# A change to a kernel

A Trainium2 kernel in raw Bass. Each change is traced through the code before it is run; then its result is given, and at the end why.

## The inputs

From the reference program:

~~~python
kernel_name = 'mk_hybrid_d1_jaxref_r8_0aa94e'
~~~

The reference program's inputs, by name, type and shape:

~~~text
L0_attn_a_x: float32 [4, 512, 256]
L0_attn_a_wq_down: float32 [192, 256]
L0_attn_a_wq_up: float32 [2048, 192]
L0_attn_a_wq_rope: float32 [1024, 192]
L0_attn_a_q_norm_w: float32 [192]
L0_attn_a_wkv_down: float32 [64, 256]
L0_attn_a_kv_norm_w: float32 [64]
L0_attn_a_wkv_up: float32 [4096, 64]
L0_attn_a_wk_rope: float32 [64, 256]
L0_attn_a_wo: float32 [256, 2048]
L0_attn_b_W_in: float32 [256, 256]
L0_attn_b_W_out: float32 [256, 256]
L0_attn_b_log_A: float32 [32, 8]
L0_attn_b_W_dt: float32 [32, 256]
L0_attn_b_b_dt: float32 [32]
L0_ffn_lut: float32 [16]
L0_ffn_gate_idx: int32 [688, 256]
L0_ffn_up_idx: int32 [688, 256]
L0_ffn_down_idx: int32 [256, 688]
~~~

## The kernel

This version passes the check below. Parts that the changes do not touch are left out, as marked.

~~~python
import concourse.bass as bass
from concourse import mybir
from contextlib import ExitStack
F32 = mybir.dt.float32
F32R = mybir.dt.float32r
BF16 = mybir.dt.bfloat16
I32 = mybir.dt.int32
ALU = mybir.AluOpType
ACT = mybir.ActivationFunctionType
P = 128
BATCH, SEQ, DIM = 4, 512, 256
TB = SEQ // P
CK = DIM // P
HEADS, NOPE, ROPE, DV = 16, 128, 64, 128
QR, KR = 192, 64
QB = QR - P
DOWN = QR + KR + ROPE
G = 4
UNITS = TB * (HEADS // G)
BLOCKS = (HEADS // G) * TB * (TB + 1) // 2
INTER = 688
FT = INTER // P
TAIL = INTER - FT * P
UP0 = 64
GT = 2 * FT + 1
GW = 2 * FT * P + UP0 + TAIL
LUT = 16
SM_SCALE = float(NOPE + ROPE) ** -0.5
LN_EPS, RMS_EPS = 1e-5, 1e-6
BIG = 1e30
# ... lines 31 to 36 stand in the diff
    return n // (HEADS // G)
def blocks_before(n):
    if n < 0:
        return blocks_before(UNITS + n) - blocks_before(UNITS)
    return sum(tile_of(m) + 1 for m in range(n))
def on_dve(n, h):
    return tile_of(n % UNITS) == TB - 1 and h == G - 1
def by_dve(n, k=0):
    whole, rest = divmod(n, UNITS)
    in_batch = [on_dve(m, h) for m in range(UNITS) for h in range(G)]
    return whole * sum(in_batch) + sum(in_batch[:G * rest + k])
def by_act(n, k=0):
    return G * n + k - by_dve(n, k)
def step_of(b, nb, step, n, *k):
    if 0 <= n < UNITS:
        step(b, n, *k)
    elif n >= UNITS and nb is not None:
        step(nb, n - UNITS, *k)
def ahead(s, b, nb):
    u, m = (s, b + 1) if s < UNITS + 4 else (s - UNITS, BATCH + 1 if nb is None else nb + 1)
    return (u, m) if m <= BATCH else (-1, None)
def token_count(b, k):
    return 1 + 14 * b + k - 4 * (b - (k == 0)) if b else 1 + k
def free_after(e, sem, count):
    if not (isinstance(count, int) and count <= 0):
        e.wait_ge(sem, count)
class Arena:
    def __init__(self, nc, start, size):
        self.nc, self.at, self.end = nc, start, start + size
    def __call__(self, name, shape, dt):
        n = 2 if dt == BF16 else 4
        for s in shape[1:]:
            n *= s
        t = self.nc.alloc_sbuf_tensor_at(name, shape, dt, offset=self.at)
        self.at += (n + 31) // 32 * 32
        assert self.at <= self.end, (name, self.at, self.end)
        return t
def build(nc, x_in, wq_down, wq_up, wq_rope, q_norm_w, wkv_down, kv_norm_w, wkv_up, wk_rope, wo,
          w_in, w_out, log_a, w_dt, b_dt, lut_in, gate_idx, up_idx, down_idx,
          c_ident, c_mask, c_cos, c_sin, out):
    ctx = ExitStack()
    with ctx:
# ... lines 79 to 82 left out
        w_gu = keep("w_gu", [P, GT, DIM], F32)
        w_dn = keep("w_dn", [P, CK * INTER], F32)
        raw_gu = nc.alloc_sbuf_tensor_at("raw_gu", [P, GT, DIM], I32, offset=keep.at - 4 * (GT * DIM + CK * INTER))
        raw_dn = nc.alloc_sbuf_tensor_at("raw_dn", [P, CK, INTER], I32, offset=keep.at - 4 * CK * INTER)
# ... lines 87 to 91 left out
        cos2 = keep("cos2", [P, TB, ROPE], F32)
        sin2 = keep("sin2", [P, TB, ROPE], F32)
        mask = keep("mask", [P, TB * P], F32)
        ident = keep("ident", [P, P], F32)
        lut = keep("lut", [P, LUT], F32)
        qn_a = keep("qn_a", [P, 1], F32)
        qn_b = keep("qn_b", [P, 1], F32)
        kvn = keep("kvn", [P, KR], F32)
# ... lines 100 to 111 left out
        AT_COLS = BATCH * TB
# ... lines 113 to 128 left out
        wa_hi = r1("wa_hi", [P, HEADS, 2, KR], F32R)
        wa_lo = r1("wa_lo", [P, HEADS, 2, KR], F32R)
        wb_hi = r1("wb_hi", [P, HEADS, 2, KR], F32R)
        wb_lo = r1("wb_lo", [P, HEADS, 2, KR], F32R)
# ... lines 133 to 149 left out
        k_rot = r2("k_rot", [P, TB, ROPE], F32)
# ... lines 151 to 155 left out
        v_hl = r2("v_hl", [P, 2, TB, 2, KR], F32R)
        prep_at = r2.at
        q_tok = r2("q_tok", [P, 2, G, P], F32)
        q_rot = r2("q_rot", [P, G, ROPE], F32)
# ... lines 160 to 162 left out
        late_at = r2.at
        pt_hi = r2("pt_hi", [P, 2, G, P], F32R)
        pt_lo = r2("pt_lo", [P, 2, G, P], F32R)
        o_a = r2("o_a", [P, 2, G, P], F32R)
        o_b = r2("o_b", [P, 2, G, P], F32R)
        r2f = Arena(nc, r2_at, r2_size)
        st_hi = r2f("st_hi", [P, CK, SEQ], F32R)
        st_lo = r2f("st_lo", [P, CK, SEQ], F32R)
        silu = r2f("silu", [P, 2, SEQ], F32)
        h_f = r2f("h_f", [P, 2, SEQ], F32)
        xp = r2f("xp", [P, CK, SEQ], F32)
        sp = r2f("sp", [P, CK, SEQ], F32)
        dts = r2f("dts", [P, CK, SEQ], F32)
        decay = r2f("decay", [P, CK, SEQ], F32)
        ys = r2f("ys", [P, CK, SEQ], F32)
        y_hi = r2f("y_hi", [P, CK, SEQ], F32R)
        y_lo = r2f("y_lo", [P, CK, SEQ], F32R)
        wdt_t = r2f("wdt_t", [P, CK, DIM], F32)
        ssm_nat = nc.alloc_sbuf_tensor_at("ssm_nat", [P, 3, CK, DIM], F32, offset=r2_at)
        r2p = Arena(nc, prep_at, late_at - prep_at)
        dn_nat = r2p("dn_nat", [P, 5, DIM], F32)
        wqr = r2p("wqr", [P, HEADS // 2, QR + QB], F32)
        wkn = r2p("wkn", [P, HEADS, KR], F32)
        wv2 = nc.alloc_sbuf_tensor_at("wv2", [P, HEADS, 2, KR], F32, offset=late_at - 4 * G * SEQ)
        wo_t = nc.alloc_sbuf_tensor_at("wo_t", [P, HEADS, DIM], F32, offset=late_at)
        GC = GT * DIM // 8
        hot = nc.alloc_sbuf_tensor_at("hot", [P, GC], F32, offset=lut_at)
        total = nc.alloc_sbuf_tensor_at("total", [P, GC], F32, offset=lut_at + 4 * GC)
        GU_CHUNKS, DN_CHUNKS = GT * DIM // GC, -(-CK * INTER // GC)
        bank = [nc.alloc_psum_tensor(f"bank{i}", [P, 512], F32) for i in range(8)]
        def sem(name):
            return ctx.enter_context(nc.semaphore(name))
        x_in_s = [sem(f"x_in{b}") for b in range(BATCH)]
        const_in, bias_in, ident_in, tables_in = sem("const_in"), sem("bias_in"), sem("ident_in"), sem("tables_in")
        dnat_in, ssm_in, wkn_in, wv_in, wqr_in, wo_in = (
            sem(n) for n in ("dnat_in", "ssm_in", "wkn_in", "wv_in", "wqr_in", "wo_in"))
        wqu_in = [sem(f"wqu_in{k}") for k in range(2)]
        gu_in, dn_in = sem("gu_in"), sem("dn_in")
        consts = sem("consts")
        pads = sem("pads")
        a_exp, a_ready = sem("a_exp"), sem("a_ready")
# ... lines 204 to 209 stand in the diff
        at_bn, at_agg, at_ref = sem("at_bn"), sem("at_agg"), sem("at_ref")
        at_root = sem("at_root")
        wo_b_in = sem("wo_b_in")
        xt_mm, xt_hi_s, xt_lo_s = sem("xt_mm"), sem("xt_hi_s"), sem("xt_lo_s")
        dp_mm, dp_cp, sq, rms_ref, tok = (
            sem(n) for n in ("dp_mm", "dp_cp", "sq", "rms_ref", "tok"))
        tok_q = sem("tok_q")
        at_mm, at_hi, at_lo = sem("at_mm"), sem("at_hi"), sem("at_lo")
        qa_mm, qa_cp, q_rope = sem("qa_mm"), sem("qa_cp"), sem("q_rope")
        qt_mm, qt_hi_s, qt_lo_s = sem("qt_mm"), sem("qt_hi_s"), sem("qt_lo_s")
        s_mm, s_max, s_exp = sem("s_mm"), sem("s_max"), sem("s_exp")
        recip_s, norm_a, norm_d = sem("recip_s"), sem("norm_a"), sem("norm_d")
        pt_mm, pt_hi_s, pt_lo_s, pv_mm = sem("pt_mm"), sem("pt_hi_s"), sem("pt_lo_s"), sem("pv_mm")
        o_hi_s, o_lo_s, y_mm = sem("o_hi_s"), sem("o_lo_s"), sem("y_mm")
        o_dup = [sem(f"o_dup{k}") for k in range(2)]
        x_add, f_add, s_add = sem("x_add"), sem("f_add"), sem("s_add")
        gu_mm, silu_s, hf_s, hhi_s, hlo_s, dn_mm = (
            sem(n) for n in ("gu_mm", "silu_s", "hf_s", "hhi_s", "hlo_s", "dn_mm"))
        xp_mm, xp_cp, dt_mm, so_mm = sem("xp_mm"), sem("xp_cp"), sem("dt_mm"), sem("so_mm")
        sp_act, sp_relu, dt_sum, dec_s, scan_s = (
            sem(n) for n in ("sp_act", "sp_relu", "dt_sum", "dec_s", "scan_s"))
        y_hi_s, y_lo_s = sem("y_hi_s"), sem("y_lo_s")
        stored = sem("stored")
        block = ctx.enter_context(nc.Block())
        def t_down(c):
            def pe(e, o):
                for r, rows in ((0, P), (1, P), (2, ROPE)):
                    last = nc.tensor.transpose(o[:, r * P:r * P + rows], dn_nat[0:rows, r, c * P:(c + 1) * P],
                                               ident[0:rows, 0:rows])
                return last
            def act(e, o):
                return nc.scalar.copy(down_hi[:, c, :], o[:, 0:DOWN])
            def dve(e, o):
                return nc.vector.tensor_tensor(down_lo[:, c, :], o[:, 0:DOWN], down_hi[:, c, :], ALU.subtract)
            return pe, act, dve
        def split_scaled(o, hi, lo, s):
            def act(e, b):
                return nc.scalar.activation(hi, o(b), ACT.Copy, scale=s[:, 0:1])
            def dve(e, b):
                return nc.vector.scalar_tensor_tensor(out=lo, in0=o(b), scalar=s[:, 0:1],
                                                      in1=hi, op0=ALU.mult, op1=ALU.subtract)
            return act, dve
        def t_nope(part, k):
            hs = slice(8 * k, 8 * k + 8)
            hi, lo, s = ((wa_hi, wa_lo, qn_a), (wb_hi, wb_lo, qn_b))[part]
            def pe(e, o):
                for j in range(8):
                    last = nc.tensor.matmul(o[:, j * KR:(j + 1) * KR], wqu[:, 8 * k + j, part * P:(part + 1) * P],
                                            wkn[:, 8 * k + j, :], start=True, stop=True)
                return last
            return (pe, *split_scaled(lambda b: b[:, :].rearrange("p (h r) -> p h r", h=8),
                                      hi[:, hs, 0, :], lo[:, hs, 0, :], s))
        def t_rope(part, k):
# ... lines 263 to 312 left out
        def t_dt_in():
# ... lines 314 to 319 left out
            _, act, dve = t_ssm(1)
            return pe, act, dve
        def t_vo(k):
# ... lines 323 to 330 left out
            def dve(e, o):
                return nc.vector.tensor_tensor(wo_b[0:KR, 2 * k:2 * k + 2, :],
                                               o[0:KR, :].rearrange("p (h n) -> p h n", h=2),
                                               wo_a[0:KR, 2 * k:2 * k + 2, :], ALU.subtract)
            return pe, act, dve
        def t_gu(c, k):
            lo_t, hi_t = 4 * k, min(4 * k + 4, GT)
            c0, c1 = lo_t * P, min(hi_t * P, GW)
            def pe(e, o):
                for t in range(lo_t, hi_t):
                    n = min(P, GW - t * P)
                    last = nc.tensor.transpose(o[:, (t - lo_t) * P:(t - lo_t) * P + n], w_gu[0:n, t, c * P:(c + 1) * P],
# ... lines 343 to 349 left out
        def t_dn(k):
            tail = k == FT // 2
            def pe(e, o):
                for j in range(2):
                    f = 2 * k + j
                    n = min(P, INTER - f * P)
                    for r in range(CK):
                        last = nc.tensor.transpose(o[0:n, j * DIM + r * P:j * DIM + (r + 1) * P],
                                                   w_dn[:, r * INTER + f * P:r * INTER + f * P + n], ident[:, :])
# ... lines 359 to 381 left out
        gu_sums = (LUT - 1) * GU_CHUNKS
        dn_sums = (LUT - 1) * DN_CHUNKS
        G_TASKS = [(lut_sum, gu_sums, t_gu(c, k), 2 + 2 * k + c) for k in range(3) for c in range(CK)]
        L_TASKS = [(lut_sum, gu_sums + dn_sums, t_dn(k), 4 + k) for k in range(3)]
# ... lines 386 to 397 left out
        def pe_tasks(e, k0, k1):
            for k in range(k0, k1):
                load, count, (pe, _, _), at = TASKS[k]
# ... lines 401 to 409 left out
                free_after(e, prep_dve, bank_free(k))
                pe(e, bank[at]).then_inc(prep_mm, 1)
        def act_tasks(e, k0, k1):
            for k in range(k0, k1):
                _, _, (_, act, _), at = TASKS[k]
# ... lines 415 to 421 left out
        def dve_tasks(e, k0, k1):
            for k in range(k0, k1):
                _, _, (_, _, dve), at = TASKS[k]
# ... lines 425 to 437 left out
        def rsqrt_step(k, sem_, c0, v, r, t):
# ... lines 439 to 442 left out
            elif k == 1:
                last = e.tensor_scalar(r.bitcast(I32), t.bitcast(I32), -1.0, float(0x5F3759DF), ALU.mult, ALU.add)
            elif k % 3 == 2:
                last = e.tensor_tensor(t, r, r, ALU.mult)
            elif k % 3 == 0:
                last = e.scalar_tensor_tensor(out=t, in0=t, scalar=-0.5, in1=v, op0=ALU.mult, op1=ALU.mult)
            else:
                last = e.scalar_tensor_tensor(out=r, in0=t, scalar=1.5, in1=r, op0=ALU.add, op1=ALU.mult)
            last.then_inc(sem_, 1)
        LN_STEPS = TB + 1 + RSQRT + TB
        def first_stats():
# ... lines 454 to 461 left out
            e.tensor_scalar(at_v[:, tiles], at_mv[:, tiles, 1], LN_EPS, None, ALU.add).then_inc(at_ref, 1)
# ... lines 463 to 472 left out
        def rest_aggregate(k0, k1):
            e = nc.vector
            e.wait_ge(at_bn, TB + k1)
            settle(2 * G)
            for k in range(k0, k1):
                e.bn_aggr(at_mv[:, TB + k, :], at_stats[:, TB + k, :]).then_inc(at_agg, 1)
        def rest_variance():
            e, tiles = nc.vector, slice(TB, BATCH * TB)
            e.wait_ge(at_agg, BATCH * TB)
            e.tensor_scalar(at_v[:, tiles], at_mv[:, tiles, 1], LN_EPS, None, ALU.add).then_inc(rms_ref, 1)
        def at_norm(p, t, e=nc.vector):
            free_after(e, xt_mm, 2 * p)
# ... lines 485 to 491 left out
            e.tensor_scalar(xn[:, t, :], rows(x).rearrange("p a d -> p (a d)"), rows(at_mv)[:, :, 0], rows(at_r),
                            ALU.subtract, ALU.mult).then_inc(ln_norm, 1)
        def ln_step(k, p, xb):
# ... lines 495 to 501 left out
            elif k == TB:
# ... lines 503 to 508 left out
                e.tensor_scalar(ln_v[:, :], mv[:, :, 1], LN_EPS, None, ALU.add).then_inc(ln_ref, 1)
            elif k <= TB + RSQRT:
                rsqrt_step(k - TB - 1, ln_ref, c0, ln_v[:, :], ln_r[:, :], ln_t[:, :])
            elif k < LN_STEPS:
# ... lines 513 to 515 left out
                e.tensor_scalar(xn[:, t, :], rows(t), mv[:, t, 0:1], ln_r[:, t:t + 1],
                                ALU.subtract, ALU.mult).then_inc(ln_norm, 1)
# ... lines 518 to 553 left out
        def dve_x_add(b, t, o):
            xr = x[:, bass.ds(b * TB + t, 1), :].rearrange("p a d -> p (a d)")
            nc.vector.tensor_tensor(xr, o[:, 0:DIM], xr, ALU.add).then_inc(x_add, 1)
# ... lines 557 to 575 left out
        primed = {
            "act": [qa_cp, s_exp],
# ... lines 578 to 584 left out
        def _(sp_):
# ... lines 586 to 591 left out
            sp_.dma_start(dn_nat[QB:QB + KR, 1, :], wkv_down[:, :]).then_inc(dnat_in, 16)
# ... lines 593 to 600 left out
            qrr = wq_rope.rearrange("(g hh r two) q -> hh two r g q", hh=2, two=2, r=ROPE // 2)
# ... lines 602 to 613 left out
            for k in range(2):
                hs = slice(HEADS // 2 * k, HEADS // 2 * (k + 1))
                sp_.wait_ge(prep_act, V0 + 4 * k + 4)
                sp_.dma_start(wo_b[KR:P, hs, :].bitcast(F32), wo_a[KR:P, hs, :].bitcast(F32)).then_inc(wo_b_in, 16)
# ... lines 618 to 623 left out
                for c in range(CK):
                    sp_.dma_start(ssm_nat[:, 1, c, :],
                                  w_dt[c * hpc:(c + 1) * hpc, :].unsqueeze(1).to_broadcast([hpc, DIM // 32, DIM]))\
                        .then_inc(ssm_in, 16)
            def duplicate(b, n):
                sp_.wait_ge(o_hi_s, b * UNITS + n + 1)
                sp_.dma_start(o_b[0:KR, n % 2, :, :].bitcast(F32), o_a[0:KR, n % 2, :, :].bitcast(F32)).then_inc(o_dup[n % 2], 16)
            for b in range(BATCH):
                for n in range(UNITS):
                    duplicate(b, n)
                    if b == BATCH - 1 and n == 0:
                        load_ssm()
            for b in range(BATCH):
                for t in range(TB):
                    sp_.wait_ge(f_add, BATCH * TB + b * TB + t + 1)
                    sp_.dma_start(outr[b, :, t, :], x[:, b * TB + t, :]).then_inc(stored, 16)
            sp_.wait_ge(stored, 16 * BATCH * TB)
        @block.gpsimd
        def _(pool):
            nc.gpsimd.memset(raw_gu[:, GT - 1, :].bitcast(F32), 0.0).then_inc(pads, 1)
            pool.wait_ge(pads, 1)
            pool.wait_ge(wqu_in[0], 16)
            nc.gpsimd.tensor_copy(wqu[:, 0:8, QR:QR + QB], wqu[:, 0:8, P:QR]).then_inc(qu_dup, 1)
            pool.wait_ge(wqr_in, 64)
            nc.gpsimd.tensor_copy(wqr[:, :, QR:QR + QB], wqr[:, :, P:QR]).then_inc(qr_dup, 1)
            pool.wait_ge(wqu_in[1], 16)
            nc.gpsimd.tensor_copy(wqu[:, 8:16, QR:QR + QB], wqu[:, 8:16, P:QR]).then_inc(qu_dup, 1)
            for t in range(TB):
                at_norm(1, t, nc.gpsimd)
            pool.wait_ge(wv_in, 16)
            nc.gpsimd.tensor_copy(wv2[:, :, 1, :], wv2[:, :, 0, :]).then_inc(v_dup, 1)
            pool.wait_ge(wo_in, 16)
            for k, src in enumerate((gate_idx, up_idx)):
                pool.dma_start(raw_gu[:, k:2 * FT:2, :],
                               src[0:FT * P, :].rearrange("(t p) d -> p t d", p=P)).then_inc(gu_in, 16)
                pool.dma_start(raw_gu[k * UP0:k * UP0 + TAIL, GT - 1, :], src[FT * P:INTER, :]).then_inc(gu_in, 16)
            pool.dma_start(raw_dn[:, :, :], down_idx.rearrange("(c p) f -> p c f", p=P)).then_inc(dn_in, 16)
            hpc = P // (DIM // 32)
            for c in range(CK):
                pool.dma_start(dt_bias[:, c:c + 1],
                               b_dt[c * hpc:(c + 1) * hpc].unsqueeze(1).unsqueeze(2).to_broadcast([hpc, DIM // 32, 1]))\
                    .then_inc(bias_in, 16)
# ... lines 666 to 687 stand in the diff
            act.dma_start(qn_a[:, :], q_norm_w[0:P].unsqueeze(1)).then_inc(const_in, 16)
            for k in range(2):
                act.dma_start(qn_b[k * QB:(k + 1) * QB, :], q_norm_w[P:QR].unsqueeze(1)).then_inc(const_in, 16)
            act.dma_start(kvn[:, :], kv_norm_w.unsqueeze(0).to_broadcast([P, KR])).then_inc(const_in, 16)
            act.dma_start(lut[:, :], lut_in.unsqueeze(0).to_broadcast([P, LUT])).then_inc(const_in, 16)
            for c in range(CK):
                act.dma_start(a_neg[:, c:c + 1], log_a.rearrange("h (e a) -> (h e) a", a=1)[c * P:(c + 1) * P, :])\
                    .then_inc(const_in, 16)
            act.wait_ge(consts, 1)
            nc.scalar.activation(warm[:, 0:1], one[:, :], ACT.Sqrt)
            act.wait_ge(at_ref, 1)
            nc.scalar.activation(at_t[:, 0:TB], at_v[:, 0:TB], ACT.Sqrt).then_inc(at_root, 1)
            nc.scalar.activation(warm[:, 2 * BATCH + 2:2 * BATCH + 3], one[:, :], ACT.Exp)
            def down_copy(b, t):
                act.wait_ge(dp_mm, b * TB + t + 1)
                if t == 0:
                    act.wait_ge(at_mm, 1 + 3 * b)
                    act.wait_ge(tok, token_count(b, 0))
                nc.scalar.copy(cd[:, t, :], down_bank(b, t)[:, 0:DOWN]).then_inc(dp_cp, 1)
            def mean_squares(b, t):
                if b:
                    act.wait_ge(dp_cp, b * TB + t + 1)
                else:
                    act.wait_ge(dp_mm, t + 1)
                tile = cd[:, t, :] if b else down_bank(0, t)
                for k, (c0, c1) in enumerate(((0, QR), (QR, QR + KR))):
                    if t + k:
                        act.wait_ge(sq, (b * TB + t) * 2 + k)
                    nc.scalar.activation(squares[:, 0:c1 - c0], tile[:, c0:c1], ACT.Square,
                                         scale=float(c1 - c0) ** -0.5, accum_out=ms[:, 2 * t + k:2 * t + k + 1])\
                        .then_inc(sq, 1)
            def query_scale(b, k):
                act.wait_ge(rms_ref, (RSQRT + 1) * (b + 1) + 1)
                for t in (2 * k, 2 * k + 1):
                    nc.scalar.activation(cd[:, t, 0:QR], cd[:, t, 0:QR], ACT.Copy, scale=rms_r[:, 2 * t:2 * t + 1])\
                        .then_inc(tok_q, 1)
            def feature_high(b, k):
                dst, src, _, _ = feature_major(b, k)
                act.wait_ge(at_mm, 1 + 3 * b + k + 1)
                nc.scalar.copy(dst, src).then_inc(at_hi, 1)
            def exp(b, n, h):
                w = (tile_of(n) + 1) * P
                act.wait_ge(s_max, b * HEADS * TB + G * n + h + 1)
                if h == 0:
                    free_after(act, pt_mm, b * BLOCKS + blocks_before(n - 1))
# ... lines 733 to 735 left out
            def q_copy(b, n):
                act.wait_ge(qa_mm, b * UNITS + n + 1)
                free_after(act, qt_mm, b * UNITS + n - 1)
                nc.scalar.copy(q_tok[:, n % 2, :, 0:KR], heads(bank[0])[:, :, 0:KR]).then_inc(qa_cp, 1)
            def qt_high(b, n):
                act.wait_ge(qt_mm, b * UNITS + n + 1)
                free_after(act, s_mm, b * HEADS * TB + G * (n - 1))
# ... lines 743 to 751 left out
            def pt_high(b, n, j):
# ... lines 753 to 756 left out
                free_after(act, pv_mm, b * BLOCKS + c - 1)
                nc.scalar.copy(pt_hi[:, c % 2, :, :].rearrange("p h d -> p (h d)"), bank[4 + c % 2][:, :])\
                    .then_inc(pt_hi_s, 1)
            def out_high(b, n):
                act.wait_ge(pv_mm, b * BLOCKS + blocks_before(n + 1))
                free_after(act, y_mm, b * UNITS + n - 1)
                nc.scalar.copy(o_a[:, n % 2, :, :].rearrange("p h d -> p (h d)"), bank[6][:, :])\
                    .then_inc(o_hi_s, 1)
            def act_slot(s, b, nb):
                def do(step, n, *k):
                    step_of(b, nb, step, n, *k)
# ... lines 768 to 830 left out
            def gate(k, m):
                act.wait_ge(gu_mm, GU * k + 2 * m + 1)
                free_after(act, hf_s, (FT + 1) * k + m - 1)
# ... lines 834 to 845 left out
            def dt_abs(b, m):
                act.wait_ge(dt_mm, CK * b + m + 1)
                free_after(act, dt_sum, CK * b)
                nc.scalar.activation(sp[:, m, :], bank[6 + m][:, :], ACT.Abs, bias=dt_bias[:, m:m + 1])\
                    .then_inc(sp_act, 1)
            def dt_relu(b, m):
                free_after(act, dec_s, CK * b)
                nc.scalar.activation(dts[:, m, :], bank[6 + m][:, :], ACT.Relu, bias=dt_bias[:, m:m + 1])\
                    .then_inc(sp_relu, 1)
            def xp_copy(b):
                free_after(act, scan_s, CK * b)
# ... lines 857 to 859 left out
            def y_high(b, m):
                act.wait_ge(scan_s, CK * b + m + 1)
                free_after(act, so_mm, CK * b)
# ... lines 863 to 869 left out
            def decays(b):
                free_after(act, scan_s, CK * b)
# ... lines 872 to 948 left out
        def _(dve):
# ... lines 950 to 957 left out
            half = ROPE // 2
            TOKEN_STEPS = 1 + RSQRT + 2 * TB + 4
            def token_step(k, b):
                kr = cd[:, :, QR + KR:DOWN]
                c0 = (RSQRT + 1) * b + 2
                n = k - 1 - RSQRT
                if k == 0:
                    dve.wait_ge(sq, (b + 1) * 2 * TB)
                    nc.vector.tensor_scalar(rms_v[:, :], ms[:, :], RMS_EPS, None, ALU.add).then_inc(rms_ref, 1)
                elif n < 0:
                    cols = slice(AT_COLS if b else TB, AT_COLS + 2 * TB)
                    rsqrt_step(k - 1, rms_ref, c0, both_v[:, cols], both_r[:, cols], both_t[:, cols])
                elif n < TB:
                    dve.wait_ge(rms_ref, c0 + RSQRT)
                    nc.vector.tensor_scalar(cd[:, n, 0:QR], cd[:, n, 0:QR], rms_r[:, 2 * n:2 * n + 1], None, ALU.mult)\
                        .then_inc(tok, 1)
                elif n < 2 * TB:
                    t = n - TB
                    dve.wait_ge(rms_ref, c0 + RSQRT)
                    nc.vector.scalar_tensor_tensor(out=cd[:, t, QR:QR + KR], in0=cd[:, t, QR:QR + KR],
                                                   scalar=rms_r[:, 2 * t + 1:2 * t + 2], in1=kvn[:, :],
                                                   op0=ALU.mult, op1=ALU.mult).then_inc(tok, 1)
                elif n < 2 * TB + 2:
                    a = slice(0, half) if n == 2 * TB else slice(half, ROPE)
                    o = slice(half, ROPE) if n == 2 * TB else slice(0, half)
                    nc.vector.tensor_tensor(k_rot[:, :, a], kr[:, :, o], sin2[:, :, a], ALU.mult).then_inc(tok, 1)
                elif n == 2 * TB + 2:
                    dve.wait_ge(tok, token_count(b, 10))
                    nc.vector.tensor_tensor(kr, kr, cos2[:, :, :], ALU.mult).then_inc(tok, 1)
                elif n == 2 * TB + 3:
                    dve.wait_ge(tok, token_count(b, 11))
                    nc.vector.tensor_tensor(kr, kr, k_rot[:, :, :], ALU.add).then_inc(tok, 1)
            def split_values(b):
                kv = cd[:, :, QR:QR + KR]
                nc.vector.tensor_copy(v_hl[:, b % 2, :, 0, :], kv).then_inc(tok, 1)
                dve.wait_ge(tok, token_count(b, 13))
                nc.vector.tensor_tensor(v_hl[:, b % 2, :, 1, :], kv, v_hl[:, b % 2, :, 0, :], ALU.subtract).then_inc(tok, 1)
            def feature_low(b, k):
                dst_hi, src, dst, hi = feature_major(b, k)
                dve.wait_ge(at_hi, 3 * b + k + 1)
                nc.vector.tensor_tensor(dst, src, hi, ALU.subtract).then_inc(at_lo, 1)
            def row_max(b, n, h):
                w = (tile_of(n) + 1) * P
                dve.wait_ge(s_mm, b * HEADS * TB + G * n + h + 1)
                free_after(dve, s_exp, 1 + b * HEADS * TB + G * (n - 2) + h + 1)
                settle(n % 2 * G + h)
                nc.vector.tensor_tensor_reduce(out=bank[2 + h % 2][:, 0:w], in0=bank[2 + h % 2][:, 0:w],
                                               in1=mask[:, TB * P - w:TB * P], scale=1.0, scalar=3e38,
                                               op0=ALU.add, op1=ALU.min,
                                               accum_out=bias_m[:, n % 2, h:h + 1]).then_inc(s_max, 1)
            def rope_q(b, n):
                i = tile_of(n)
                q, raw = q_tok[:, n % 2, :, KR:P], heads(bank[0])[:, :, KR:P]
                cs = cos2[:, i:i + 1, :].to_broadcast([P, G, ROPE])
                s0 = sin2[:, i:i + 1, 0:half].to_broadcast([P, G, half])
                s1 = sin2[:, i:i + 1, half:ROPE].to_broadcast([P, G, half])
                k = b * 4 * UNITS + 4 * n
                dve.wait_ge(qa_cp, 1 + b * UNITS + n + 1)
                free_after(dve, qt_mm, b * UNITS + n - 1)
                nc.vector.tensor_tensor(q, raw, cs, ALU.mult).then_inc(q_rope, 1)
# ... lines 1018 to 1025 stand in the diff
                nc.vector.tensor_tensor(qt_lo[:, n % 2, :, :].rearrange("p h d -> p (h d)"), bank[1][:, :],
                                        qt_hi[:, n % 2, :, :].rearrange("p h d -> p (h d)"), ALU.subtract)\
                    .then_inc(qt_lo_s, 1)
            def recip(b, n, k):
                dve.wait_ge(s_exp, 1 + b * HEADS * TB + G * n + 2 * k + 2)
                free_after(dve, norm_a, b * by_act(UNITS) + by_act(n - 2, 2 * k + 2))
                if on_dve(n - 2, 2 * k + 1):
                    free_after(dve, norm_d, b * by_dve(UNITS) + by_dve(n - 2, 2 * k + 2))
                nc.vector.reciprocal(rden[:, n % 2, 2 * k:2 * k + 2], den[:, n % 2, 2 * k:2 * k + 2])\
                    .then_inc(recip_s, 1)
            def normalise(b, n, h):
                if not on_dve(n, h):
                    return
                w = (tile_of(n) + 1) * P
                dve.wait_ge(recip_s, 2 * (b * UNITS + n) + h // 2 + 1)
                nc.vector.tensor_scalar(prob[:, n % 2, h, 0:w], prob[:, n % 2, h, 0:w],
                                        rden[:, n % 2, h:h + 1], None, ALU.mult).then_inc(norm_d, 1)
            def pt_low(b, n, j):
                if j > tile_of(n):
                    return
                c = blocks_before(n) + j
                dve.wait_ge(pt_hi_s, b * BLOCKS + c + 1)
                free_after(dve, pv_mm, b * BLOCKS + c - 1)
                nc.vector.tensor_tensor(pt_lo[:, c % 2, :, :].rearrange("p h d -> p (h d)"), bank[4 + c % 2][:, :],
                                        pt_hi[:, c % 2, :, :].rearrange("p h d -> p (h d)"), ALU.subtract)\
                    .then_inc(pt_lo_s, 1)
            def out_low(b, n):
                dve.wait_ge(o_hi_s, b * UNITS + n + 1)
                nc.vector.tensor_tensor(o_b[KR:P, n % 2, :, :].rearrange("p h d -> p (h d)"), bank[6][0:KR, :],
                                        o_a[0:KR, n % 2, :, :].rearrange("p h d -> p (h d)"), ALU.subtract)\
                    .then_inc(o_lo_s, 1)
            def add_output(b, n):
                if n % (HEADS // G) == HEADS // G - 1:
                    dve.wait_ge(y_mm, b * UNITS + n + 1)
                    dve_x_add(b, tile_of(n), bank[7])
            def front(s):
                if s == 0:
                    for k in range(TOKEN_STEPS - 2, TOKEN_STEPS):
                        token_step(k, 0)
                    dve_tasks(dve, N1, N1 + 1)
                    dve_tasks(dve, *early_tasks(0))
                if s == 1:
# ... lines 1068 to 1071 left out
                    nc.vector.tensor_scalar(a_neg[:, :], a_neg[:, :], -1.0, None, ALU.mult).then_inc(a_ready, 1)
# ... lines 1073 to 1077 left out
            def dve_slot(s, b, nb):
                def do(step, n, *k):
                    step_of(b, nb, step, n, *k)
# ... lines 1081 to 1177 left out
            def hidden(k, m):
# ... lines 1179 to 1181 left out
                free_after(dve, hlo_s, (FT + 1) * k + m - 1)
                if m < FT:
                    nc.vector.tensor_tensor(h_f[:, m % 2, :], bank[2 + m % 2][:, :], silu[:, m % 2, :],
                                            ALU.mult).then_inc(hf_s, 1)
                else:
                    nc.vector.tensor_tensor(h_f[0:TAIL, m % 2, :], bank[m % 2][UP0:UP0 + TAIL, :],
                                            silu[UP0:UP0 + TAIL, m % 2, :], ALU.mult).then_inc(hf_s, 1)
# ... lines 1189 to 1196 left out
            def ffn_norm(k, k0, k1):
                n = k + 1
                if n < STEPS:
                    if k0 == 0 and n >= BATCH:
                        dve.wait_ge(s_add, CK * (n - BATCH + 1))
                    for j in range(k0, k1):
                        ln_step(j, ffn_xt(n), n % BATCH)
            def ssm_norm(b, k0, k1):
                for j in range(k0, k1):
# ... lines 1206 to 1208 left out
            def softplus_sum(b):
                dve.wait_ge(sp_act, 4 * b + 4)
                dve.wait_ge(sp_relu, CK * b + 2)
                for m in range(CK):
                    nc.vector.tensor_tensor(dts[:, m, :], dts[:, m, :], sp[:, m, :], ALU.add).then_inc(dt_sum, 1)
            def scan(b, m):
                dve.wait_ge(dec_s, CK * b + m + 1)
                dve.wait_ge(xp_cp, CK * b + m + 1)
                free_after(dve, y_hi_s, CK * b)
                free_after(dve, y_lo_s, CK * b)
                nc.vector.tensor_tensor_scan(ys[:, m, :], decay[:, m, :], xp[:, m, :], 0.0,
                                             ALU.mult, ALU.add).then_inc(scan_s, 1)
            def y_low(b):
                free_after(dve, so_mm, CK * b)
# ... lines 1223 to 1226 left out
            def ssm_add(b):
                dve.wait_ge(f_add, TB * (b + 1))
                for j in range(CK):
                    dve.wait_ge(so_mm, CK * b + j + 1)
                    xr = x[:, b * TB + 2 * j:b * TB + 2 * j + 2, :].rearrange("p a d -> p (a d)")
                    nc.vector.tensor_tensor(xr, bank[3 - j][:, :], xr, ALU.add).then_inc(s_add, 1)
            def ffn_add(k, t):
# ... lines 1234 to 1237 left out
                nc.vector.tensor_tensor(xr, out_bank(t)[:, 0:DIM], xr, ALU.add).then_inc(f_add, 1)
# ... lines 1239 to 1303 left out
                hidden(0, 2)
                low(0, 2)
                dve_tasks(dve, L0, L0 + 2)
                hidden(0, 3)
                low(0, 3)
                dve_tasks(dve, L0 + 2, S0 + 1)
                hidden(0, 4)
                low(0, 4)
                hidden(0, 5)
                dve_xt(ffn_xt(1))
                low(0, 5)
                dve_tasks(dve, S0 + 1, S1 - 1)
                nxt = ssm_in_of(1)
                for t in range(TB):
                    ffn_add(0, t)
                    ssm_norm(nxt, t, t + 1)
                    if t == 1:
                        dve_tasks(dve, S1 - 1, S1)
            dve.wait_ge(x_add, 1 + BATCH * TB)
            dve_first()
            for k in range(1, STEPS):
                dve_step(k)
        @block.tensor
        def _(pe):
            prime(pe, "pe")
            pe.wait_ge(ident_in, 16)
            pe_xt(0)
            pe_tasks(pe, D0, N0)
            def down(b, t):
                tt = slice(t * P, (t + 1) * P)
                split_mm(down_bank(b, t)[:, 0:DOWN],
                         [(xt_hi[:, c, tt], xt_lo[:, c, tt], down_hi[:, c, :], down_lo[:, c, :])
                          for c in range(CK)], True, True).then_inc(dp_mm, 1)
            def to_features(b, k):
                _, o, _, _ = feature_major(b, k)
                c0, c1 = ((0, P), (P, QR), (QR, DOWN))[k]
                for t in range(TB):
                    last = nc.tensor.transpose(o[:, t * P:(t + 1) * P], cd[:, t, c0:c1], ident[:, :])
                last.then_inc(at_mm, 1)
            def q_up(b, n):
                tt = slice(tile_of(n) * P, (tile_of(n) + 1) * P)
                g = n % (HEADS // G)
                def w(m):
                    return m[:, g * G:(g + 1) * G, :, :].rearrange("p h a r -> p (h a r)")
                pe.wait_ge(qa_cp, 1 + b * UNITS + n)
                free_after(pe, q_rope, 4 * (b * UNITS + n) - 1)
                if n == 0:
                    pe.wait_ge(at_hi, 3 * b + 2)
                    pe.wait_ge(at_lo, 3 * b + 2)
                o = bank[0][:, :]
                nc.tensor.matmul(o, qa_hi[:, b % 2, tt], w(wa_hi), start=True, stop=False)
                nc.tensor.matmul(o, qa_hi[:, b % 2, tt], w(wa_lo), start=False, stop=False)
                nc.tensor.matmul(o, qa_lo[:, b % 2, tt], w(wa_hi), start=False, stop=False)
                nc.tensor.matmul(o, qb_hl[:, b % 2, tt], w(wb_hi), start=False, stop=False)
                nc.tensor.matmul(o, qb_hl[:, b % 2, tt], w(wb_lo), start=False, stop=True).then_inc(qa_mm, 1)
            def q_transpose(b, n):
                pe.wait_ge(q_rope, 4 * (b * UNITS + n + 1))
                pe.wait_ge(qa_cp, 1 + b * UNITS + n + 1)
                pe.wait_ge(qt_lo_s, 1 + b * UNITS + n)
                for h in range(G):
                    last = nc.tensor.transpose(bank[1][:, h * P:(h + 1) * P], q_tok[:, n % 2, h, :], ident[:, :])
                last.then_inc(qt_mm, 1)
            def scores(b, n, h):
                w = (tile_of(n) + 1) * P
                if h == 0:
                    pe.wait_ge(qt_hi_s, b * UNITS + n + 1)
                    pe.wait_ge(qt_lo_s, 1 + b * UNITS + n + 1)
                if h == 0 and n == 0:
                    pe.wait_ge(at_hi, 3 * b + 3)
                    pe.wait_ge(at_lo, 3 * b + 3)
                free_after(pe, s_exp, 1 + b * HEADS * TB + G * n + h - 1)
                split_mm(bank[2 + h % 2][:, 0:w],
                         [(qt_hi[:, n % 2, h, :], qt_lo[:, n % 2, h, :], kt_hi[:, b % 2, 0:w], kt_lo[:, b % 2, 0:w])],
                         True, True).then_inc(s_mm, 1)
            def p_transpose(b, n, j):
                if j > tile_of(n):
                    return
                c = blocks_before(n) + j
                if j == 0:
                    pe.wait_ge(norm_a, b * by_act(UNITS) + by_act(n + 1))
                    if on_dve(n, G - 1):
                        pe.wait_ge(norm_d, b * by_dve(UNITS) + by_dve(n + 1))
                free_after(pe, pt_lo_s, b * BLOCKS + c - 1)
                for h in range(G):
                    last = nc.tensor.transpose(bank[4 + c % 2][:, h * P:(h + 1) * P],
                                               prob[:, n % 2, h, j * P:(j + 1) * P], ident[:, :])
                last.then_inc(pt_mm, 1)
            def values(b, n, j):
                if j > tile_of(n):
                    return
                c = blocks_before(n) + j
                if j == 0:
                    pe.wait_ge(o_lo_s, 1 + b * UNITS + n)
                if j == 0 and n == 0:
                    pe.wait_ge(tok, token_count(b, 14))
                v = v_hl[:, b % 2, j, :, :].rearrange("p a r -> p (a r)")
                pe.wait_ge(pt_hi_s, b * BLOCKS + c + 1)
                nc.tensor.matmul(bank[6][:, :], v, pt_hi[:, c % 2, :, :].rearrange("p h d -> p (h d)"),
                                 start=j == 0, stop=False)
                pe.wait_ge(pt_lo_s, b * BLOCKS + c + 1)
                nc.tensor.matmul(bank[6][:, :], v, pt_lo[:, c % 2, :, :].rearrange("p h d -> p (h d)"),
                                 start=False, stop=j == tile_of(n)).then_inc(pv_mm, 1)
# ... lines 1406 to 1418 left out
            def pe_slot(s, b, nb):
                def do(step, n, *k):
                    step_of(b, nb, step, n, *k)
# ... lines 1422 to 1514 left out
            def up(o, c0, cols):
                pairs = [(gu_hi[:, c, c0:c0 + cols], gu_lo[:, c, c0:c0 + cols], xt_hi[:, c, :], xt_lo[:, c, :])
                         for c in range(CK)]
                split_mm(o[0:cols, :], pairs, True, True).then_inc(gu_mm, 1)
            def gate_up(k, m):
                free_after(pe, hf_s, (FT + 1) * k + m - 1)
                if m < 2:
                    free_after(pe, f_add, TB * (k - 1) + m + 1)
# ... lines 1523 to 1529 left out
            def projections(b):
                wait_xt(pe, ssm_xt(b))
                for j, at, done in ((1, 6, dt_mm), (0, 4, xp_mm)):
                    for m in range(CK):
                        mm = slice(m * P, (m + 1) * P)
                        split_mm(bank[at + m][:, :],
                                 [(ssm_hi[:, j, c, mm], ssm_lo[:, j, c, mm], st_hi[:, c, :], st_lo[:, c, :])
                                  for c in range(CK)], True, True).then_inc(done, 1)
# ... lines 1538 to 1550 left out
            def ffn_down(k, si, inside=None):
                for pair in range(0, TB, 2):
# ... lines 1553 to 1557 left out
                    for t in (pair, pair + 1):
                        if pair == 0:
                            pe.wait_ge(hf_s, (FT + 1) * k + FT + t)
                        else:
                            free_after(pe, f_add, TB * (k - 1) + t + 1)
# ... lines 1563 to 1628 left out
def _constants(np):
# ... lines 1630 to 1632 left out
    inv = (1.0 / np.float32(10000.0) ** (np.arange(0, ROPE, 2, dtype=np.float32) / np.float32(ROPE))).astype(np.float32)
    ang = np.outer(np.arange(SEQ, dtype=np.float32), inv).astype(np.float32)
    c, s = np.cos(ang), np.sin(ang)
    cos2 = np.concatenate([c, c], 1).reshape(TB, P, ROPE).transpose(1, 0, 2)
    sin2 = np.concatenate([-s, s], 1).reshape(TB, P, ROPE).transpose(1, 0, 2)
    return {"ident": ident, "mask": mask, "cos2": np.ascontiguousarray(cos2), "sin2": np.ascontiguousarray(sin2)}
def kernel(**inputs):
# ... lines 1640 to 1646 left out
    for name, value in named:
        a = _np.ascontiguousarray(value)
        arrays[f"in_{name}_dram"] = a
        args.append(nc.dram_tensor(f"in_{name}_dram", a.shape, _mybir.dt.from_np(a.dtype), kind="ExternalInput").ap())
# ... lines 1651 to 1654 left out
~~~

## The check

Each version is built for the chip and then run in the instruction-level simulator with its race detector on. The run must end, and the outputs must be finite and agree with the reference within bounds. A version can fail by a data race, a semaphore race, a deadlock, NaN or inf, wrong values, a read of memory that it has not written, or a refusal by the build. The simulator fills memory that was never written with NaN and refuses most reads of bytes that still belong to an earlier tile.

## Change 1, to the kernel above

~~~diff
--- before.py
+++ after.py
@@ -31,6 +31,8 @@
 DEPTH = 6
 GAPS = 13
 LEAD = 8
+ADD_FROM = 4
+BETWEEN = (7, 7, 7, 6, 5, 5, 5, 5, 5, 5, 6, 6, 7, 7, 7, 7)
 TOKEN_AT = (0, 2, 3, 8, 10)
 NORM_AT = (1, 9)
 def tile_of(n):
@@ -204,6 +206,7 @@
         qn_ready = sem("qn_ready")
         qu_dup, qr_dup, v_dup = sem("qu_dup"), sem("qr_dup"), sem("v_dup")
         lut_hot, lut_sum = sem("lut_hot"), sem("lut_sum")
+        lut_idx = sem("lut_idx")
         prep_mm, prep_act, prep_dve = sem("prep_mm"), sem("prep_act"), sem("prep_dve")
         ln_stats, ln_aggr, ln_ref, ln_norm = (
             sem(n) for n in ("ln_stats", "ln_aggr", "ln_ref", "ln_norm"))
@@ -666,22 +669,51 @@
             pool.wait_ge(const_in, 16 * 7)
             pool.wait_ge(gu_in, 64)
             pool.wait_ge(dn_in, 16)
-            n_hot = n_sum = 0
-            for raw, w_flat in ((raw_gu[:, :, :].rearrange("p t d -> p (t d)"), w_gu[:, :, :].rearrange("p t d -> p (t d)")),
-                                (raw_dn[:, :, :].rearrange("p c f -> p (c f)"), w_dn[:, :])):
-                cols = raw.shape[1]
-                for c in range(0, cols, GC):
-                    n = min(GC, cols - c)
-                    for v in range(LUT):
-                        nc.gpsimd.tensor_scalar((hot if v else total)[:, 0:n], raw[:, c:c + n], float(v),
-                                                lut[:, v:v + 1], ALU.is_equal, ALU.mult).then_inc(lut_hot, 1)
-                        n_hot += 1
-                        pool.wait_ge(lut_hot, n_hot)
-                        if v:
-                            dst = total[:, 0:n] if v < LUT - 1 else w_flat[:, c:c + n]
-                            nc.gpsimd.tensor_tensor(dst, total[:, 0:n], hot[:, 0:n], ALU.add).then_inc(lut_sum, 1)
-                            n_sum += 1
-                            pool.wait_ge(lut_sum, n_sum)
+            flat = [(raw[:, c:c + n], w[:, c:c + n]) for raw, w in (
+                (raw_gu[:, :, :].rearrange("p t d -> p (t d)"), w_gu[:, :, :].rearrange("p t d -> p (t d)")),
+                (raw_dn[:, :, :].rearrange("p c f -> p (c f)"), w_dn[:, :]))
+                for c in range(0, raw.shape[1], GC) for n in (min(GC, raw.shape[1] - c),)]
+            def lookup(k):
+                raw, w = flat[k // (2 * LUT)]
+                n, chunk, step = w.shape[1], k // (2 * LUT), k % (2 * LUT)
+                v = step // 2
+                if step == 0:
+                    nc.gpsimd.tensor_copy(w, raw).then_inc(lut_idx, 1)
+                    pool.wait_ge(lut_idx, chunk + 1)
+                elif step % 2:
+                    nc.gpsimd.tensor_scalar((hot if v else total)[:, 0:n], w, float(v), lut[:, v:v + 1],
+                                            ALU.is_equal, ALU.mult).then_inc(lut_hot, 1)
+                    pool.wait_ge(lut_hot, chunk * LUT + v + 1)
+                else:
+                    dst = total[:, 0:n] if v < LUT else w
+                    nc.gpsimd.tensor_tensor(dst, total[:, 0:n], hot[:, 0:n], ALU.add).then_inc(lut_sum, 1)
+                    pool.wait_ge(lut_sum, chunk * (LUT - 1) + v - 1)
+            def last_sum(chunk):
+                _, w = flat[chunk]
+                n = w.shape[1]
+                nc.gpsimd.tensor_tensor(w, total[:, 0:n], hot[:, 0:n], ALU.add).then_inc(lut_sum, 1)
+                pool.wait_ge(lut_sum, (chunk + 1) * (LUT - 1))
+            def lookups(k0, k1):
+                for k in range(k0, min(k1, LOOKUPS)):
+                    if k % (2 * LUT) == 2:
+                        continue
+                    lookup(k)
+                    if k % (2 * LUT) == 2 * LUT - 1:
+                        last_sum(k // (2 * LUT))
+            def rope_add(b, n):
+                q = q_tok[:, n % 2, :, KR:P]
+                pool.wait_ge(q_rope, b * 4 * UNITS + 4 * n + 3)
+                nc.gpsimd.tensor_tensor(q, q, q_rot[:, :, :], ALU.add).then_inc(q_rope, 1)
+            LOOKUPS = 2 * LUT * len(flat)
+            done = 0
+            for b in range(BATCH):
+                for n in range(UNITS):
+                    if b or n >= ADD_FROM:
+                        rope_add(b, n)
+                        step = BETWEEN[n]
+                        lookups(done, done + step)
+                        done += step
+            lookups(done, LOOKUPS)
         @block.scalar
         def _(act):
             prime(act, "act")
@@ -1018,8 +1050,9 @@
                 free_after(dve, q_rope, k)
                 nc.vector.tensor_tensor(q_rot[:, :, 0:half], raw[:, :, half:ROPE], s0, ALU.mult).then_inc(q_rope, 1)
                 nc.vector.tensor_tensor(q_rot[:, :, half:ROPE], raw[:, :, 0:half], s1, ALU.mult).then_inc(q_rope, 1)
-                dve.wait_ge(q_rope, k + 3)
-                nc.vector.tensor_tensor(q, q, q_rot[:, :, :], ALU.add).then_inc(q_rope, 1)
+                if b == 0 and n < ADD_FROM:
+                    dve.wait_ge(q_rope, k + 3)
+                    nc.vector.tensor_tensor(q, q, q_rot[:, :, :], ALU.add).then_inc(q_rope, 1)
             def qt_low(b, n):
                 dve.wait_ge(qt_hi_s, b * UNITS + n + 1)
                 free_after(dve, s_mm, b * HEADS * TB + G * (n - 1))
~~~

### Trace

1. Hunks, in order.
 - Hunk 1 adds `ADD_FROM = 4` and the 16-entry tuple `BETWEEN`.
 - Hunk 2 adds semaphore `lut_idx`.
 - Hunk 3 rewrites the Pool table lookup over `raw_gu`, `raw_dn`, `w_gu`, `w_dn`, `hot`, `total`, `lut`, with `lut_idx`, `lut_hot`, `lut_sum`. It also adds `rope_add` on `q_tok`, `q_rot`, `q_rope`, and interleaves the two.
 - Hunk 4 keeps the DVE rotary add only for `b == 0 and n < ADD_FROM`.

2. Chunk arithmetic. GT = 11 and GC = 11*256//8 = 352, so GU_CHUNKS = 8. CK*INTER = 1376 gives DN_CHUNKS = 4, the last chunk being 1376 - 1056 = 320 wide. `flat` has 12 entries and LOOKUPS = 384. The tuple sums to 97 (27 + 30 + 12 + 28). Batch 0 skips its first four entries and consumes 70, and the other three consume 291, so `done` ends at 361. `lookups(done, LOOKUPS)` then runs the last 23. Every step is executed once. `LOOKUPS` is assigned before the first call of `lookups`, so the closure resolves.

3. One chunk by hand, chunk 0.
 - Step 0 copies; `lut_idx` becomes 1 and is awaited.
 - Step 1 has v = 0 and writes `total`; `lut_hot` is 1.
 - Step 2 is skipped. Step 3 has v = 1 and writes `hot`; `lut_hot` is 2.
 - Step 4 has v = 2, adds into `total`, and waits `lut_sum` >= 1. Step 5 writes `hot` for v = 2; `lut_hot` is 3.
 - Step 30 has v = 15 and waits 14. Step 31 makes `lut_hot` 16, and `last_sum` writes w and waits 15.
 Chunk 11 ends at `lut_hot` 192 and `lut_sum` 180. These match `gu_sums` = 120 and `gu_sums + dn_sums` = 180. The branch `else w` in `lookup` is never taken, since v is at most 15; `last_sum` does that work.

4. Does a pause between lookup steps lose ordering? Every lookup instruction is followed by a wait on its own completion, so `hot` in step 5 cannot overwrite what step 4 still reads. An intervening `rope_add` touches only `q_tok` and `q_rot`. Closed by the `pool.wait_ge` after each op.

5. Is `tensor_copy(w, raw)` safe although the buffers alias? `raw_gu` is placed at `keep.at - 4 * (GT * DIM + CK * INTER)`, which is where `w_gu` starts, and `raw_dn` lies on `w_dn`. Source and destination are therefore the same addresses, 4 bytes per element, converted element for element. There is no shifted overlap. Later compares read `w` as fp32 after the `lut_idx` wait, and the integers are small. Raw bytes come from DMAs awaited by `gu_in` 64 and `dn_in` 16, and the padding from the memset awaited by `pads`. Chunks are disjoint, so writing one result does not touch another's indices. All operands are in SBUF, so Pool may use them.

6. Can stretching the lookups deadlock? A PE task waiting for `lut_sum` before attention ends could stop `rope_add`. G_TASKS use banks `2 + 2 * k + c`, that is 2 to 7, which scores, transposes, values and output use throughout attention. L_TASKS use 4 to 6. Printed DVE work places L0 after `hidden(0, 2)`, past attention. Pool reaches 255, the end of gate/up, in batch 2: 70 + 97 = 167 before it, 264 after it. The tail runs after the last `rope_add` with no wait on another engine. The PE calls for G are left out, but the banks point to the phase after attention. No printed line shows a cycle.

7. Can Pool fail to reach its first `rope_add`, unit 4? After earlier preparation, which includes the waits of `at_norm(1, t, nc.gpsimd)`, it needs `wo_in`, `gu_in`, `dn_in`, `const_in`. All four are plain loads. Units 0 to 3 keep their DVE add, so Pool has time. No cycle.

8. Counts of `q_rope`. Batch 0, unit 3: k = 12, DVE makes 13, 14, 15, 16. Unit 4: k = 16, DVE makes 17, 18, 19; Pool waits 4*4 + 3 = 19, then makes 20. PE `q_transpose` waits 4*5 = 20. Last unit of batch 3: k = 252, DVE reaches 255, Pool 256, PE waits 256. Four increments per unit remain, and Pool reads `q` and `q_rot` only after all three DVE writes.

9. Can the next unit's DVE increment stand in for Pool's? For unit 5, DVE's first write gives one increment before `free_after(dve, q_rope, k)` with k = 20. If Pool's add of unit 4 were still pending, 19 plus this one would be 20: the wait and PE's transpose could both be met early, and `q_rot` overwritten. So something must hold rope 5 behind Pool's add 4.
 The printed waits of `rope_q(5)` are `qa_cp` >= 7, which needs `q_up(5)`, and `qt_mm` >= 4, which covers transposes 0 to 3 only. `q_up(5)` waits `qa_cp` >= 6 and `q_rope` >= 19. These alone do not supply the order.

10. What could supply it is queue order. If PE issues `q_transpose(4)` before `q_up(5)`, then that in-order engine has waited 20 first, and `qa_mm` and `qa_cp` carry the order. If DVE issues `qt_low(4)` before `rope_q(5)`, its wait reaches `qt_mm` through `qt_hi_s` and gives the same. ACT with `qt_high(4)` before `q_copy(5)` does too. The Trainium skill's tensor engine page says matmuls start and complete in program order, so the first chain is sound where that order holds. The bodies of `pe_slot`, `act_slot` and `dve_slot` are left out, so which holds cannot be read. The minimal wait 4n - 1 and the double-buffered `q_tok` hint that `q_up` may run ahead on PE, but ACT or DVE order could still close it. The question stays open.

11. Other accesses to `q_tok`. Unit n + 2 writes the same slot only after `qt_mm` >= b*UNITS + n + 1 (`free_after(dve, qt_mm, ...)`, and the same in `q_copy`), so it follows the transpose of unit n, which follows Pool's add. `q_up`'s bank 0 is read by ACT's `q_copy` and by the first three DVE ops, which wait for that copy through `qa_cp`, so its wait of 4n - 1 still frees it. Closed.

12. `hot` and `total` now live longer, at `lut_at`, whose neighbours are left out. Consumers of the sums still wait on the same `lut_sum` totals, and all sums still end after the last hot write. No printed line reuses these bytes unordered.

13. Weighing. Lookup counts, values and legality all close. The riskiest new access is Pool's read of `q_rot` against the next unit's DVE write. The count k alone does not close it; any one of three slot orders does, through `q_transpose`'s wait `4 * (b * UNITS + n + 1)`. No printed line shows all three orders reversed, so a pass is the forecast, with a semaphore race on `q_rope` as the chief alternative.

Verdict before the run: it passes the check (chance of passing: 60 in 100).

### Result

The version failed with a semaphore race.

~~~text
SemaphoreRace: DVE (I-4367) increments semaphore 155:q_rope from 20 to 21 and is not ordered after PE (I-8603)'s wait for it >= 20, which can be met by Pool (I-369) (incremented it to 20) and also by this update: on hardware the wait may pass after either.
~~~

## Trying a fix

Step 9 found it: with `k` = 20, PE's `q_transpose(4)` waits 20, which Pool's add or DVE's first increment of `rope_q(5)` (here 20 to 21) can meet. The repair must order that increment after Pool's; putting `free_after(dve, q_rope, k)` before it does so for every unit.

~~~diff
--- before.py
+++ after.py
@@ -1047,6 +1047,6 @@
                 dve.wait_ge(qa_cp, 1 + b * UNITS + n + 1)
                 free_after(dve, qt_mm, b * UNITS + n - 1)
+                free_after(dve, q_rope, k)
                 nc.vector.tensor_tensor(q, raw, cs, ALU.mult).then_inc(q_rope, 1)
-                free_after(dve, q_rope, k)
                 nc.vector.tensor_tensor(q_rot[:, :, 0:half], raw[:, :, half:ROPE], s0, ALU.mult).then_inc(q_rope, 1)
                 nc.vector.tensor_tensor(q_rot[:, :, half:ROPE], raw[:, :, 0:half], s1, ALU.mult).then_inc(q_rope, 1)
~~~

At count 19 only Pool can now bring `q_rope` to 20, so DVE's 21 follows the increment that PE's wait counted, and `q_rot` is overwritten only after Pool's read. Counts stay the same. The new risk is that DVE stalls before work on which Pool's first add depends; Pool's printed waits there are for loads and earlier preparation, so a cycle is unlikely. The later use of `hot` and `total`, beside left-out neighbours, remains the other risk. Chance of passing: 82 in 100.

The patched version passed the check.

The run shows the reported race gone and no other fault behind it; a chip was not used. The patch cures the fault by adding order, and gives up the overlap of a unit's first multiply with Pool's previous add. A separate semaphore for the adds could keep it, so the try's "must order that increment after Pool's" is too strict; an order after PE's wait would also do. The forecast's "loads and earlier preparation" omits `rope_add`'s wait on its own unit's multiplies; "a cycle is unlikely" rested partly on left-out lines.

## Why change 1 failed

The rule behind the message: an update that could meet a wait in place of the intended one must be ordered after that wait, or after the increments that it counted. Before the change DVE made all four increments in its own order, so the add always came first.

By the printed waits and the message, a chip is exposed too (not run): with Pool late, PE can read `q_tok` without the add, and `q_rot` can be overwritten.

The trace in hindsight. Step 9 found the exact pair. Step 10 rightly listed three queue orders that would close it and left the question open. Step 13 ("any one of three slot orders does") turned that open question into a pass because no line "shows all three orders reversed", which reverses the burden of proof.

One printed wait hinted against the first order, as step 10 noted: if `q_transpose(4)` preceded `q_up(5)`, the latter's wait of `4 * (b * UNITS + n) - 1` would be redundant. The message shows that none of the three orders held for this pair, since any one of them would have put DVE's increment after PE's wait.

Step 11 is also closed wrongly: it says the transpose "follows Pool's add", resting on the very wait that step 9 had shown to be ambiguous. In the patched version that statement becomes true. The recounts in steps 2, 3 and 8 hold, but step 2's "Every step is executed once" is false as worded: step 2 of each chunk is skipped, as step 3 says.

To carry over. When one of several increments of a shared counter moves to another engine, check whether the old engine's next-round increment can complete a wait meant for the moved one; waits or queue order must put it after that wait or after the increments that the wait counted, or the counters must be split.
